# A change to a kernel

A Trainium2 kernel in raw Bass for eight cores. Each change is traced through the code before it is run; then its result is given, and at the end why.

## The inputs

From the reference program:

~~~python
kernel_name = 'mk_xattn_seq_d4_seqx_r4_b9c2e9'
~~~

The reference program's inputs, by name, type and shape, before any split over the cores:

~~~text
x: float32 [8, 256, 256]
ctx_768: float32 [8, 77, 192]
mask_BxS2_if1: int32 [8, 77]
L0_xattn_ln1_g: float32 [256]
L0_xattn_ln1_b: float32 [256]
L0_xattn_ln2_g: float32 [256]
L0_xattn_ln2_b: float32 [256]
L0_xattn_ln3_g: float32 [256]
L0_xattn_ln3_b: float32 [256]
L0_xattn_sa_wq: float32 [256, 1024]
L0_xattn_sa_wk: float32 [256, 1024]
L0_xattn_sa_wv: float32 [256, 1024]
L0_xattn_sa_wo: float32 [1024, 256]
L0_xattn_sa_bo: float32 [256]
L0_xattn_ca_wq: float32 [256, 1024]
L0_xattn_ca_wk: float32 [192, 1024]
L0_xattn_ca_wv: float32 [192, 1024]
L0_xattn_ca_wo: float32 [1024, 256]
L0_xattn_ca_bo: float32 [256]
L0_xattn_ff_w1: float32 [256, 2048]
L0_xattn_ff_b1: float32 [2048]
L0_xattn_ff_w2: float32 [1024, 256]
L0_xattn_ff_b2: float32 [256]
L1_xattn_wq1: float32 [1024, 256]
L1_xattn_wk1: float32 [1024, 256]
L1_xattn_wv1: float32 [1024, 256]
L1_xattn_wo1: float32 [256, 1024]
L1_xattn_bo1: float32 [256]
L1_xattn_wq2: float32 [1024, 256]
L1_xattn_wk2: float32 [1024, 192]
L1_xattn_wv2: float32 [1024, 192]
L1_xattn_wo2: float32 [256, 1024]
L1_xattn_bo2: float32 [256]
L1_xattn_w_geglu: float32 [2048, 256]
L1_xattn_b_geglu: float32 [2048]
L1_xattn_w_ffout: float32 [256, 1024]
L1_xattn_b_ffout: float32 [256]
L1_xattn_ln1_g: float32 [256]
L1_xattn_ln1_b: float32 [256]
L1_xattn_ln2_g: float32 [256]
L1_xattn_ln2_b: float32 [256]
L1_xattn_ln3_g: float32 [256]
L1_xattn_ln3_b: float32 [256]
L2_xattn_Wq: float32 [256, 2048]
L2_xattn_Wk: float32 [192, 2048]
L2_xattn_Wv: float32 [192, 2048]
L2_xattn_Wo: float32 [2048, 256]
L2_xattn_gamma: float32 [256]
L2_xattn_beta: float32 [256]
L3_xattn_ln1_g: float32 [256]
L3_xattn_ln1_b: float32 [256]
L3_xattn_ln2_g: float32 [256]
L3_xattn_ln2_b: float32 [256]
L3_xattn_ln3_g: float32 [256]
L3_xattn_ln3_b: float32 [256]
L3_xattn_Wq1: float32 [256, 1024]
L3_xattn_Wk1: float32 [256, 1024]
L3_xattn_Wv1: float32 [256, 1024]
L3_xattn_Wo1: float32 [1024, 256]
L3_xattn_bo1: float32 [256]
L3_xattn_Wq2: float32 [256, 1024]
L3_xattn_Wk2: float32 [192, 1024]
L3_xattn_Wv2: float32 [192, 1024]
L3_xattn_Wo2: float32 [1024, 256]
L3_xattn_bo2: float32 [256]
L3_xattn_Wff1: float32 [256, 2048]
L3_xattn_bff1: float32 [2048]
L3_xattn_Wff2: float32 [1024, 256]
L3_xattn_bff2: float32 [256]
~~~

## The kernel

This version passes the check below. Parts that the changes do not touch are left out, as marked.

~~~python
import numpy as np
import concourse.bass as bass
from concourse import mybir
F32 = mybir.dt.float32
F32R = mybir.dt.float32r
I32 = mybir.dt.int32
ALU = mybir.AluOpType
ACT = mybir.ActivationFunctionType
AX = mybir.AxisListType
P = 128
NCORES = 8
SEQ, DM = 256, 256
NKEY, DCTX = 77, 192
KEYP = NKEY + 1
HEADS, DH = 16, 64
DATT = HEADS * DH
SCALE = DH ** -0.5
PAIRS = HEADS // 2
DFF = 4 * DM
FFT = DFF // P
MHEADS, MDH = 8, 256
MPAIRS = MHEADS // 2
MSCALE = MDH ** -0.5
JT = SEQ // P
KT = DM // P
CROWS, CT = 96, DCTX // 96
CHUNK = 1024
NSLOT = 12
NSTAGE = 5
NWHOLE = 6
EPS = 1e-5
MASKED = 2.0 ** 127
BLOCKS = 3
PHASES = [("self", 0), ("cross", 0), ("ff", 0), ("self", 1), ("cross", 1), ("ff", 1), ("masked", 0),
# ... lines 35 to 41 stand in the diff
CHUNKS_OF = {
    "self": ["QK0", "V0", "QK1", "V1", "O0", "QK2", "QK3", "O1"],
    "cross": ["Q0", "O0", "Q1", "O1"],
    "ff": ["GA0", "GA1", "D0", "GA2", "GA3", "D1"],
    "masked": [],
}
CONTEXT = ["K0", "V0", "K1", "V1"]
SPLIT_NAMES = [(_g, _n) for _g, (_kind, _) in enumerate(PHASES) for _n in CHUNKS_OF[_kind]]
WHOLE_NAMES = []
for _g in (1, 2, 4, 5):
    if PHASES[_g][0] == "cross":
        WHOLE_NAMES += [(_g, _n) for _n in CONTEXT]
    WHOLE_NAMES += [(_g, f"{FOLD_NAMES[FOLD_AFTER[_g]]}{_u}") for _u in range(MPAIRS)]
WHOLE_NAMES += [(EARLY_CONTEXT, _n) for _n in CONTEXT]
WHOLE_AFTER = {11: 1, 12: 1, 13: 1, 14: 1, 15: 1, 16: 1, 20: 1, 22: 2, 23: 1, 25: 1, 26: 3, 31: 4, 39: 3, 40: 1, 44: 3, 48: 3}
STREAM = []
for _n, _name in enumerate(SPLIT_NAMES):
    STREAM.append(_name)
    _done = sum(WHOLE_AFTER[_k] for _k in WHOLE_AFTER if _k < _n)
    STREAM += WHOLE_NAMES[_done:_done + WHOLE_AFTER.get(_n, 0)]
# ... lines 62 to 70 left out
def rows_of(i):
    g, name = STREAM[i]
    return CROWS if name[:2] in ("MK", "MV") or (PHASES[g][0] == "cross" and name[0] in "KV") else P
def build(nc, x_in, w_in, ctx_in, mask_in, ln_in, ffb_in, bias_in, mln_in, out):
# ... lines 75 to 80 left out
    X = sb("X", [P, JT, DM])
# ... lines 82 to 84 left out
    lnT = sb("lnT", [P, 2, BLOCKS * 3, KT])
    ffb = sb("ffb", [P, BLOCKS, 2 * FFT])
    bias = sb("bias", [P, 2, DM])
    mln = sb("mln", [P, 2, DM])
# ... lines 89 to 92 left out
    xhat = sb("xhat", [P, JT, DM])
    xT = xhat[:, :, :].rearrange("p j d -> p (j d)").rearrange("p (k t) -> p k t", k=KT)
    hTh, hTl = sb("hTh", [P, KT, SEQ], F32R), sb("hTl", [P, KT, SEQ], F32R)
    kT = sb("kT", [P, PAIRS, 2, KEYP])
    foldT, mkT = sb("foldT", [P, 2 * MHEADS, KEYP]), sb("mkT", [P, 2 * MHEADS, KEYP])
    W32 = sb("W32", [P, NWHOLE, CHUNK])
    qkh, qkl = sb("qkh", [P, 2, 512], F32R), sb("qkl", [P, 2, 512], F32R)
    qkT = sb("qkT", [P, 2, 512])
    V = sb("V", [P, JT, HEADS, DH])
    mv_ = V[0:KEYP, :, :, :].rearrange("p j i d -> p (j i d)")
    Vc = sb("Vc", [NKEY, HEADS, DH])
    prob = sb("prob", [P, 2, 512])
    negmax = sb("negmax", [P, 2, 4])
    probT = sb("probT", [P, 2, 512])
    sums, rsum = sb("sums", [P, 2, 4]), sb("rsum", [P, 2, 4])
    oTh, oTl = sb("oTh", [P, 2, SEQ], F32R), sb("oTl", [P, 2, SEQ], F32R)
    ctx = sb("ctx", [CROWS, CT, KEYP])
    maskint = sb("maskint", [1, NKEY], I32)
    mask32 = sb("mask32", [1, 2, KEYP])
    maskrow = sb("maskrow", [1, 2, KEYP], F32R)
    ones32, ones = sb("ones32", [1, P]), sb("ones", [1, P], F32R)
    warm = sb("warm", [P, 2])
    bankS = [ps("S0"), ps("S1")]
# ... lines 116 to 121 stand in the diff
                "last": [bankO, bankQ, bankT[0], bankA]}
    valuebank = [bankT[0], bankT[1], bankO, bankA]
    gatebank, upbank = [bankT[0], bankT[1], bankQ], [bankS[0], bankS[1], bankM]
    maskedbank = [bankM, bankT[1]]
    keybank = [bankQ, bankO]
    qkbank = [bankQ, bankM]
    x_loaded = [sem("x_loaded0"), sem("x_loaded1")]
    ln_loaded, ctx_loaded, ffb_loaded, mask_loaded, mln_loaded = [
        sem(n) for n in ("ln_loaded", "ctx_loaded", "ffb_loaded", "mask_loaded", "mln_loaded")]
    consts_made, mask_ready, warm_made = sem("consts_made"), sem("mask_ready"), sem("warm_made")
    keys_zeroed, eps_made = sem("keys_zeroed"), sem("eps_made")
    stage_loaded = [sem(f"stage_loaded{i}") for i in range(NSTAGE)]
    first_half_loaded = sem("first_half_loaded")
    scalar_high, vector_split, pool_split = sem("scalar_high"), sem("vector_split"), sem("pool_split")
    pool_high = sem("pool_high")
    bias_loaded = [sem("bias_loaded0"), sem("bias_loaded1")]
    ctx_padded = sem("ctx_padded")
    whole_loaded = [sem(f"whole_loaded{i}") for i in range(NWHOLE)]
    xT_by_act, xT_by_dve = sem("xT_by_act"), sem("xT_by_dve")
    stored = sem("stored")
    x_done, xb_done = sem("x_done"), sem("xb_done")
# ... lines 143 to 147 left out
    fold_ready, fold_done = sem("fold_ready"), sem("fold_done")
    S = {}
    for kind, names in {
        "self": "qk_ready qk_high qk_split v_ready v_by_act v_by_dve s_ready max_ready exp_done sum_inv p_norm "
                "pT_ready pT_by_act pT_by_dve o_ready o_high o_split o_step",
        "cross": "k_ready k_copied v_ready v_copied q_ready q_copied s_ready "
                 "max_ready exp_done sum_inv p_norm pT_ready pT_copied o_ready o_high o_split o_step",
        "ff": "a_ready g_ready gelu_done f_ready f_high f_split f_step",
        "masked": "s_ready max_ready exp_done sum_inv p_norm pT_ready pT_copied o_step r_ready y_ready",
    }.items():
        S[kind] = {n: sem(f"{kind}_{n}") for n in names.split()}
    went_on = {nc.gpsimd.engine: sem("pool_went_on"), nc.vector.engine: sem("dve_went_on")}
    def after(eng, semaphore, count):
        if count > 0:
            eng.wait_ge(semaphore, count)
    def hold(eng, semaphore, count):
        eng.wait_ge(semaphore, count)
        eng.sem_inc(went_on[eng.engine], 1)
    def norms(g):
        return sum(PHASES[i][0] != "masked" for i in range(g + 1))
    def released(i):
        g, name = STREAM[i]
        kind, blk = PHASES[g]
        s, n = S[kind], int(name[-1])
        if name[0] == "M":
            return fold_ready, MPAIRS * FOLD_AFTER[g] + n + 1
# ... lines 174 to 176 left out
        if kind == "cross":
            return {"Q": (s["q_ready"], PAIRS * blk + 4 * n + 4), "K": (s["k_ready"], 2 * blk + n + 1),
                    "V": (s["v_ready"], 2 * blk + n + 1), "O": (s["o_step"], PAIRS * blk + 4 * n + 4)}[name[0]]
        return {"G": (s["a_ready"], FFT * blk + 2 * n + 2), "D": (s["f_step"], FFT * blk + 4 * n + 4)}[name[0]]
# ... lines 181 to 184 left out
    def low(i):
# ... lines 186 to 192 left out
    def arrive(pe, g, name):
        i = INDEX[g, name]
        if i in WHOLE:
            pe.wait_ge(whole_loaded[NTH[i] % NWHOLE], 16 * (NTH[i] // NWHOLE + 1))
        else:
            pe.wait_ge(*split_of(i))
    def w_tile(g, name, lo, n):
        i = INDEX[g, name]
        return high(i)[:, lo:lo + n], low(i)[:, lo:lo + n]
# ... lines 202 to 207 left out
    def product_early(pe, terms, late, high_there, low_there, starts=(0,), between=lambda: None):
        low_passes = []
        for n, (o, lhs, rhs, _) in enumerate(terms):
            if n < len(high_there):
                pe.wait_ge(*high_there[n])
            nc.tensor.matmul(o, lhs[0], rhs[0], start=(n in starts), stop=False, skip_group_check=True)
            nc.tensor.matmul(o, *((lhs[1], rhs[0]) if late else (lhs[0], rhs[1])), start=False, stop=False,
                             skip_group_check=True)
        between()
        for n, (o, lhs, rhs, last) in enumerate(terms):
            if n < len(low_there):
                pe.wait_ge(*low_there[n])
            low_passes.append(nc.tensor.matmul(o, *((lhs[0], rhs[1]) if late else (lhs[1], rhs[0])), start=False,
                                               stop=last, skip_group_check=True))
        return low_passes
    hT = [(hTh[:, k, :], hTl[:, k, :]) for k in range(KT)]
    def hT_there(g):
        return [[(hTh_by_act, norms(g)), (hTh_by_dve, norms(g))],
                [(hT_ready, KT * (norms(g) - 1) + k + 1) for k in range(KT)]]
    def hT_tokens(j):
        return [(hTh[:, k, j * P:(j + 1) * P], hTl[:, k, j * P:(j + 1) * P]) for k in range(KT)]
    def turnbank(g):
        return {"self": (bankM, bankS[1]), "cross": (bankT[0], bankT[1]), "ff": (bankM, bankQ),
                "masked": (bankM, bankT[1])}[PHASES[g][0]]
    def pe_turn_x(pe, g):
        masked = PHASES[g][0] == "masked"
        for _ in range(IDLE_PRODUCTS.get(g, 0)):
            nc.tensor.matmul(bankM[:, 0:P], ident[:, :], ident[:, :], start=True, stop=True)
        source = X if masked else xhat
        for k in range(KT):
            for j in range(JT):
                if k == 0:
                    if masked:
# ... lines 241 to 248 stand in the diff
                    t.then_inc(xT_ready, 1)
    def weigh_pair(pe, s, p, bank, heads, keys, values, there, at=0):
        for k, v in enumerate(values):
            for hh in range(2):
                if k == 0 and hh < len(there):
                    pe.wait_ge(*there[hh])
                m = nc.tensor.matmul(bank[hh * DH:(hh + 1) * DH, at:at + SEQ], v[:, 2 * p + hh, :],
                                     probT[0:keys, heads[hh][0], heads[hh][1] + k * SEQ:heads[hh][1] + (k + 1) * SEQ],
                                     start=(k == 0), stop=(k == len(values) - 1), skip_group_check=True)
        m.then_inc(s["o_ready"], 1)
    def o_project(pe, s, g, r, p):
        if p % 4 == 0:
            arrive(pe, g, f"O{p // 4}")
        if p == 0:
            after(pe, x_done, JT * g)
        rhs = w_tile(g, f"O{p // 4}", (p % 4) * DM, DM)
        terms = [(accum[:, j, :], [o[:, p % 2, j * P:(j + 1) * P] for o in (oTh, oTl)], rhs, p == PAIRS - 1)
                 for j in range(JT)]
        product_early(pe, terms, 0, [(s["o_high"], PAIRS * r + p + 1)], [(s["o_split"], PAIRS * r + p + 1)],
                      starts=(0,) if p == 0 else ())[-1].then_inc(s["o_step"], 1)
    def pairbank(g, p):
        return bankO if (g, p) == (0, 1) else bankQ
    def pe_self(pe, g):
        s, r = S["self"], PHASES[g][1]
        def qk(p):
            if p % 2 == 0 and INDEX[g, f"QK{p // 2}"] != BY_SCALAR[0]:
                arrive(pe, g, f"QK{p // 2}")
            if p > 0:
                pe.wait_ge(s["qk_split"], PAIRS * r + p)
            if p == 0:
                after(pe, fold_done, folded_before(g) - 1)
                if g + 1 == EARLY_CONTEXT:
                    pe.wait_ge(S["cross"]["k_copied"], 2 * r + 1)
            terms = [(bankQ[:, half * SEQ:(half + 1) * SEQ],
                      w_tile(g, f"QK{p // 2}", half * 512 + k * 256 + (p % 2) * P, P), hT[k], k == KT - 1)
                     for k in range(KT) for half in range(2)]
            there = [[signal for signal in part for half in range(2)] for part in hT_there(g)] if p == 0 else ((), ())
            product_early(pe, terms, 1, *there)[-1].then_inc(s["qk_ready"], 1)
        def first_pairs():
            def term(p, half, k, q, h, **kw):
                return nc.tensor.matmul(pairbank(g, p)[:, half * SEQ:(half + 1) * SEQ],
                                        w_tile(g, "QK0", half * 512 + k * 256 + p * P, P)[q], hT[k][h],
                                        skip_group_check=True, **kw)
            high_there, low_there = hT_there(g)
            for half in range(2):
                pe.wait_ge(scalar_high, half + 1)
                for k in range(KT):
                    if half == 0:
                        pe.wait_ge(*high_there[k])
                    for p in range(2):
                        term(p, half, k, 0, 0, start=(half == 0 and k == 0), stop=False)
            for k in range(KT):
                pe.wait_ge(*low_there[k])
                for p in range(2):
                    for half in range(2):
                        term(p, half, k, 0, 1, start=False, stop=False)
            for half in range(2):
                pe.wait_ge(vector_split, half + 1)
                for p in range(2):
                    for k in range(KT):
                        m = term(p, half, k, 1, 0, start=False, stop=(k == KT - 1))
                    if half == 1:
# ... lines 311 to 316 stand in the diff
                pe.wait_ge(scalar_high, 2 * BY_SCALAR.index(INDEX[g, f"V{half}"]) + 2)
                if n == 2:
                    pe.wait_ge(s["qk_split"], 2)
                w = [w_tile(g, f"V{half}", k * 512, 512) for k in range(KT)]
                for m, (h, q) in enumerate(((0, 0), (1, 0), (0, 1))):
                    for j in range(JT):
                        for k in range(KT):
                            if m == 2 and j == 0 and k == 0:
                                arrive(pe, g, f"V{half}")
                            v = nc.tensor.matmul(valuebank[n + j][:, :], hT_tokens(j)[k][h], w[k][q],
                                                 start=(m == 0 and k == 0), stop=(m == 2 and k == KT - 1),
                                                 skip_group_check=True)
                        if m == 2:
                            v.then_inc(s["v_ready"], 1)
                return
            if j == 0:
                arrive(pe, g, f"V{half}")
            if n == 2 and g + 1 == EARLY_CONTEXT:
                pe.wait_ge(S["cross"]["k_copied"], 2 * r + 2)
            if n == 3:
                after(pe, fold_done, folded_before(g))
            for k in range(KT):
                m = product(valuebank[n][:, :], hT_tokens(j)[k], w_tile(g, f"V{half}", k * 512, 512),
                            start=(k == 0), stop=(k == KT - 1))
            m.then_inc(s["v_ready"], 1)
        def scores(p):
            pe.wait_ge(s["qk_high"], PAIRS * r + p + 1)
            if p == 0:
                after(pe, fold_done, folded_before(g))
                if g + 1 == EARLY_CONTEXT:
                    pe.wait_ge(S["cross"]["v_copied"], 2 * r + 2)
# ... lines 348 to 351 left out
            for n, (q, k) in enumerate(((qkh, qkh), (qkl, qkh), (qkh, qkl))):
# ... lines 353 to 360 left out
        def turn(h):
# ... lines 362 to 366 left out
            for k in range(JT):
                for j in range(JT):
                    t = nc.tensor.transpose(bankT[h % 2][:, k * SEQ + j * P:k * SEQ + (j + 1) * P],
# ... lines 370 to 372 left out
        def weigh(p):
            after(pe, s["o_split"], PAIRS * r + p)
# ... lines 375 to 377 left out
            there = [(s[n], PAIRS * r + p + 1) for n in ("pT_by_act", "pT_by_dve")]
            weigh_pair(pe, s, p, bankO, [(0, 0), (1, 0)], P, [V[:, j, :, :] for j in range(JT)], there)
        if g == 0:
            first_pairs()
        else:
            qk(0)
        values(0)
        values(1)
        scores(0)
        if g > 0:
            qk(1)
        values(2)
        values(3)
        for p in range(PAIRS):
            if p + 1 < PAIRS:
                scores(p + 1)
            turn(2 * p)
            if p == PAIRS - 1:
                o_project(pe, s, g, r, PAIRS - 3)
            turn(2 * p + 1)
            if p + 2 < PAIRS:
# ... lines 399 to 406 stand in the diff
        o_project(pe, s, g, r, PAIRS - 1)
        if g + 1 != EARLY_CONTEXT:
            cross_values(pe, g + 1, 0, (1, 2, 3))
            cross_keys(pe, g + 1, 1)
        if g + 1 in FOLD_AFTER:
            fold_unit(pe, g + 1, 0, (0,))
        pe_turn_x(pe, g + 1)
        if g + 1 in FOLD_AFTER:
            fold_unit(pe, g + 1, 0, (1,))
    def cross_keys(pe, g, half):
        s, r = S["cross"], PHASES[g][1]
        arrive(pe, g, f"K{half}")
        if r == 0 and half == 0:
            pe.wait_ge(ctx_loaded, 16)
            pe.wait_ge(ctx_padded, 1)
        for i in range(4):
            for c in range(CT):
                m = nc.tensor.matmul(keybank[half][:, i * KEYP:(i + 1) * KEYP],
                                     whole_tile(g, f"K{half}", c * 512 + i * P, P), ctx[:, c, :],
# ... lines 426 to 432 stand in the diff
            arrive(pe, g, f"V{half}")
        for q in quarters:
            n, c = q // CT * SEQ, q % CT
            m = nc.tensor.matmul(cross_valuebank(g, half)[0:NKEY, n:n + SEQ], ctx[:, c, 0:NKEY],
                                 whole_tile(g, f"V{half}", c * 512 + n, SEQ), start=(c == 0), stop=(c == CT - 1))
        if 3 in quarters:
            m.then_inc(s["v_ready"], 1)
    def pe_cross(pe, g):
        s, r = S["cross"], PHASES[g][1]
        def query(p):
            if p % 4 == 0:
                arrive(pe, g, f"Q{p // 4}")
# ... lines 445 to 452 stand in the diff
            if p >= 2:
                pe.wait_ge(s["p_norm"], PAIRS * r + p - 1)
            if p == 0 and g in FOLD_AFTER:
                pe.wait_ge(fold_done, folded_before(g) + 1)
            if p == 1:
                pe.wait_ge(s["v_copied"], 2 * r + 1)
            u = p % 2
            pe.wait_ge(s["q_copied"], PAIRS * r + p + 1)
            for j in range(JT):
                m = nc.tensor.matmul(bankS[u][:, j * 2 * KEYP:(j + 1) * 2 * KEYP], qkT[:, u, j * P:(j + 1) * P],
                                     kT[:, p, :, :].rearrange("p e c -> p (e c)"), start=True, stop=True)
            m.then_inc(s["s_ready"], 1)
        def turn(p):
            pe.wait_ge(s["p_norm"], PAIRS * r + p + 1)
            if p >= 2:
                pe.wait_ge(s["pT_copied"], PAIRS * r + p - 1)
            turn_quad(p % 2, bankT[p % 2]).then_inc(s["pT_ready"], 1)
        def weigh(p):
            after(pe, s["o_split"], PAIRS * r + p - p % 2)
            if p == 0:
                pe.wait_ge(s["v_copied"], 2 * r + 2)
# ... lines 474 to 481 stand in the diff
        if g != EARLY_CONTEXT:
            pe.wait_ge(x_done, JT * g)
            cross_values(pe, g, 1)
        query(3)
        for a in range(0, PAIRS, 2):
            for p in (a, a + 1):
                if p + 2 < PAIRS:
                    scores(p + 2)
                turn(p)
            for p in (a, a + 1):
                if p + 4 < PAIRS:
                    query(p + 4)
            last = a + 2 == PAIRS
            for p in (a, a + 1):
                if p >= 2:
                    o_project(pe, s, g, r, p - 2)
                if last:
                    weigh(p)
            for p in (a, a + 1):
                if not last:
                    weigh(p)
        o_project(pe, s, g, r, PAIRS - 2)
        o_project(pe, s, g, r, PAIRS - 1)
        pe_fold(pe, g)
    def query_bank(p):
        return qkbank[p % 2][:, 0:SEQ]
# ... lines 508 to 513 left out
    def folded_before(g):
        return MPAIRS * sum(i < g for i in FOLD_AFTER)
    def fold_bank(g, u):
        return foldbank["last" if g + 1 == MASKED_PHASE else PHASES[g][0]][u]
    def fold_unit(pe, g, u, parts=(0, 1)):
        stage_ = FOLD_AFTER[g]
        name = f"{FOLD_NAMES[stage_]}{u}"
        if 0 in parts:
            arrive(pe, g, name)
        bank = fold_bank(g, u)
        if bank is bankA:
            pe.wait_ge(x_done, JT * (g + 1))
        if stage_ > 0 and stage_ != 2:
            pe.wait_ge(fold_done, MPAIRS * (stage_ - 1) + u + 1)
# ... lines 528 to 534 left out
        elif stage_ == 1:
            for k in range(KT):
                for hh in range(2):
                    i = 2 * k + hh
                    for d in range(2):
                        m = nc.tensor.matmul(bank[:, i * KEYP:(i + 1) * KEYP],
                                             whole_tile(g, name, (2 * hh + d) * DM + k * P, P),
                                             foldT[:, 4 * u + 2 * hh + d, :], start=(d == 0), stop=(d == 1))
        else:
            for hh in range(2):
                for d in range(2):
                    m = nc.tensor.matmul(bank[0:KEYP, hh * DM:(hh + 1) * DM], foldT[:, 4 * u + 2 * hh + d, :],
                                         whole_tile(g, name, (2 * hh + d) * DM, DM), start=(d == 0), stop=(d == 1))
        if 1 in parts:
            m.then_inc(fold_ready, 1)
    def pe_fold(pe, g):
        ahead = MPAIRS - 2 if g + 1 == MASKED_PHASE else MPAIRS - 1
# ... lines 552 to 554 left out
        if g + 1 < len(PHASES):
            pe_turn_x(pe, g + 1)
        if g in FOLD_AFTER:
            for u in range(ahead, MPAIRS):
                fold_unit(pe, g, u)
    def pe_ff(pe, g):
        s, r = S["ff"], PHASES[g][1]
        def up(i):
            if i % 2 == 0:
                arrive(pe, g, f"GA{i // 2}")
            after(pe, s["f_split"], FFT * r + i - 2)
            if i < 2:
                after(pe, fold_done, folded_before(g) - 1 + i)
            terms = [(bank[i % 3][:, 0:SEQ], w_tile(g, f"GA{i // 2}", half * 512 + k * 256 + (i % 2) * P, P), hT[k],
                      k == KT - 1) for half, bank in enumerate((gatebank, upbank)) for k in range(KT)]
            if i == 0:
                there = [[signal for signal in part for half in range(2)] for part in hT_there(g)]
                low = product_early(pe, [terms[half * KT + k] for k in range(KT) for half in range(2)], 1, *there,
                                    starts=(0, 1))
                low[-2].then_inc(s["g_ready"], 1)
            else:
                low = product_early(pe, terms[:KT], 1, (), ()) + product_early(pe, terms[KT:], 1, (), ())
                low[KT - 1].then_inc(s["g_ready"], 1)
            low[-1].then_inc(s["a_ready"], 1)
        def down(i):
            if i % 4 == 0:
                arrive(pe, g, f"D{i // 4}")
# ... lines 582 to 591 stand in the diff
            up(i)
            down(i - 2)
        if g in FOLD_AFTER:
            fold_unit(pe, g, 0)
        down(FFT - 2)
        down(FFT - 1)
        pe_fold(pe, g)
    def pe_masked(pe, g):
        s = S["masked"]
        def scores(u):
            if u == 0:
                pe.wait_ge(fold_done, MPAIRS * 2)
            for j in range(JT):
                o = scorebank[u][:, j * 2 * KEYP:(j + 1) * 2 * KEYP]
                for k in range(KT):
                    if u == 0 and j == 0:
                        pe.wait_ge((xT_by_act, xT_by_dve)[k], 1)
                    m = nc.tensor.matmul(o, xT[:, k, j * P:(j + 1) * P],
                                         mkT[:, 4 * u + 2 * k:4 * u + 2 * k + 2, :].rearrange("p i c -> p (i c)"),
                                         start=False, stop=(k == KT - 1), skip_group_check=True)
            m.then_inc(s["s_ready"], 1)
        def turn(u):
# ... lines 614 to 616 left out
            after(pe, s["pT_copied"], u - 1)
            turn_quad(u % 2, maskedbank[u % 2]).then_inc(s["pT_ready"], 1)
        def weigh(u):
            if u == 0:
                pe.wait_ge(fold_done, MPAIRS * 4)
            pe.wait_ge(s["pT_copied"], u + 1)
            for j in range(JT):
                for hh in range(2):
                    i = quad_of(j, hh)
                    m = nc.tensor.matmul(accum[:, j, :], probT[0:NKEY, u % 2, i * P:(i + 1) * P],
                                         mv_[0:NKEY, (2 * u + hh) * MDH:(2 * u + hh + 1) * MDH],
                                         start=(u == 0 and j == 0 and hh == 0), stop=(u == MPAIRS - 1 and hh == 1),
                                         skip_group_check=True)
            m.then_inc(s["o_step"], 1)
        def mask(u):
            if u == 0:
                pe.wait_ge(mask_ready, 3)
            if u == 2:
                pe.wait_ge(fold_done, MPAIRS * 3 + 2)
            for j in range(JT):
                nc.tensor.matmul(scorebank[u][:, j * 2 * KEYP:(j + 1) * 2 * KEYP], ones[:, :],
                                 maskrow[:, :, :].rearrange("p e c -> p (e c)"), start=(j == 0), stop=False,
                                 skip_group_check=True)
        for u in range(MPAIRS):
            mask(u)
# ... lines 642 to 647 stand in the diff
                scores(u + 3)
            if u >= 1:
# ... lines 650 to 656 stand in the diff
        cross_values(pe, EARLY_CONTEXT, 1, (2, 3))
    def copy(o, i):
        return nc.scalar.activation(o, i, ACT.Copy)
    def act_split(act, i, halves_=range(2)):
        for half in halves_:
            if i == SPLIT[0] and half == 0:
                act.wait_ge(first_half_loaded, 16)
            else:
                act.wait_ge(*stage_arrival(i))
            part = slice(half * CHUNK // 2, (half + 1) * CHUNK // 2)
            copy(high(i)[:, part], staged(i)[:, part]).then_inc(scalar_high, 1)
    def act_xhat(act, g):
        act.wait_ge(xhat_centred, norms(g))
        act.wait_ge(rstd_ready, g + 1)
        nc.scalar.activation(xhat[:, 1, :], xhat[:, 1, :], ACT.Copy, scale=rstd[:, 1:2]).then_inc(xhat_by_act, 1)
    def act_hT_high(act, g, between=lambda: None):
        n = norms(g)
        act.wait_ge(xT_ready, KT * g + 1)
        gain, offset = gain_of(g, 0)
# ... lines 676 to 682 left out
    def act_x_copy(act, g):
        act.wait_ge(xT_ready, KT * g + 1)
        copy(xT[:, 0, :], turnbank(g)[0][:, 0:SEQ]).then_inc(xT_by_act, 1)
    def act_o_high(act, s, r, p, bank=bankO):
        act.wait_ge(s["o_ready"], PAIRS * r + p + 1)
        after(act, s["o_step"], PAIRS * r + p - 1)
        copy(oTh[:, p % 2, :], bank[:, 0:SEQ]).then_inc(s["o_high"], 1)
    def act_bias(act, g):
        n = norms(g) + 1
        if PHASES[g][0] != "masked" and n < norms(len(PHASES) - 1):
            after(act, xb_done, n - 1)
            act.dma_start(bias[:, n % 2, :], bias_in[n:n + 1, :].partition_broadcast(P)).then_inc(bias_loaded[n % 2], 16)
    def act_k_copy(act, r, half):
        s = S["cross"]
# ... lines 697 to 702 left out
    def act_cross_v(act, g, half):
        s, r = S["cross"], PHASES[g][1]
        act.wait_ge(s["v_ready"], 2 * r + half + 1)
        copy(Vc[:, 8 * half:8 * half + 8, :], bank_pairs(cross_valuebank(g, half), NKEY)).then_inc(s["v_copied"], 1)
    def act_self(act, g):
        s, r = S["self"], PHASES[g][1]
        c = S["cross"]
        def qk_high(p):
            act.wait_ge(s["qk_ready"], PAIRS * r + p + 1)
            after(act, s["s_ready"], PAIRS * r + p - 1)
            bank = pairbank(g, p)
            nc.scalar.activation(qkh[:, p % 2, 0:SEQ], bank[:, 0:SEQ], ACT.Copy, scale=SCALE)
            copy(qkh[:, p % 2, SEQ:512], bank[:, SEQ:512]).then_inc(s["qk_high"], 1)
# ... lines 716 to 728 left out
        def pT_copy(h):
            act.wait_ge(s["pT_ready"], HEADS * r + h + 1)
            after(act, s["o_ready"], PAIRS * r + h // 2)
            copy(probT[:, h % 2, :], bankT[h % 2][:, :]).then_inc(s["pT_by_act"], 1)
# ... lines 733 to 746 left out
        for p in range(PAIRS):
# ... lines 748 to 754 left out
            if p + 2 == PAIRS and g + 1 != EARLY_CONTEXT:
                act_k_copy(act, r, 0)
            act_o_high(act, s, r, p)
        if g + 1 != EARLY_CONTEXT:
# ... lines 759 to 761 left out
        if g + 1 != EARLY_CONTEXT:
# ... lines 763 to 774 left out
    def act_cross(act, g):
        s, r = S["cross"], PHASES[g][1]
        def q_copy(p):
            act.wait_ge(s["q_ready"], PAIRS * r + p + 1)
            after(act, s["s_ready"], PAIRS * r + p - 1)
            nc.scalar.activation(qkT[:, p % 2, 0:SEQ], query_bank(p), ACT.Copy, scale=SCALE)\
                .then_inc(s["q_copied"], 1)
        def exps(p):
            act.wait_ge(s["max_ready"], PAIRS * r + p + 1)
            for j in range(JT):
                e = exp_tiles(p % 2, bankS[p % 2], j)
            e.then_inc(s["exp_done"], 1)
        def group_high(a):
            act.wait_ge(s["o_ready"], PAIRS * r + a + 2)
            after(act, s["o_step"], PAIRS * r + a)
            copy(oTh[:, :, :].rearrange("p u t -> p (u t)"), bankO[:, :]).then_inc(s["o_high"], 2)
# ... lines 791 to 795 left out
        if g != EARLY_CONTEXT:
# ... lines 797 to 820 left out
    def act_fold_copy(act, g, u):
        stage_ = FOLD_AFTER[g]
        act.wait_ge(fold_ready, MPAIRS * stage_ + u + 1)
# ... lines 824 to 830 left out
        i.then_inc(fold_done, 1)
    def act_fold(act, g, before_last=lambda: None, table=None):
# ... lines 833 to 838 left out
        if folds and PHASES[g][0] != "cross":
# ... lines 840 to 846 left out
        elif g + 1 < len(PHASES):
# ... lines 848 to 852 left out
    def act_ff(act, g):
        s, r = S["ff"], PHASES[g][1]
        if r == 0:
            act.wait_ge(ffb_loaded, 16)
        def gelu(i):
            act.wait_ge(s["g_ready"], FFT * r + i + 1)
            after(act, s["f_ready"], FFT * r + i - 1)
            nc.scalar.activation(prob[:, i % 2, 0:SEQ], gatebank[i % 3][:, 0:SEQ], ACT.Gelu,
                                 bias=ffb[:, r, FFT + i:FFT + i + 1]).then_inc(s["gelu_done"], 1)
        def f_high(i):
            act.wait_ge(s["f_ready"], FFT * r + i + 1)
            after(act, s["f_step"], FFT * r + i - 1)
            copy(qkh[:, i % 2, 0:SEQ], upbank[i % 3][:, 0:SEQ]).then_inc(s["f_high"], 1)
        for i in range(FFT):
            gelu(i)
            f_high(i)
        act_fold(act, g, table=ACT.Exp if g + 1 < len(PHASES) else None)
        act_bias(act, g)
    def act_masked(act, g):
        s = S["masked"]
# ... lines 873 to 877 left out
        for u in range(MPAIRS):
            exps(u)
        act_k_copy(act, BLOCKS - 1, 0)
        act_cross_v(act, EARLY_CONTEXT, 0)
# ... lines 882 to 884 left out
        act_cross_v(act, EARLY_CONTEXT, 1)
    def minus(o, a, high_):
        return nc.vector.tensor_tensor(o, a, high_.bitcast(F32), ALU.subtract)
    def dve_split(dve, i, halves_=range(2)):
        for half in halves_:
            dve.wait_ge(scalar_high, 2 * BY_SCALAR.index(i) + half + 1)
            part = slice(half * CHUNK // 2, (half + 1) * CHUNK // 2)
            minus(low(i)[:, part], staged(i)[:, part], high(i)[:, part]).then_inc(vector_split, 1)
    def dve_stats(dve, n, written):
        for j in range(JT):
            hold(dve, *written(j))
            nc.vector.bn_stats(bnst[:, j, 0:6], X[:, j, :]).then_inc(bn_ready, 1)
# ... lines 897 to 900 left out
    def dve_xhat(dve, g):
        nc.vector.tensor_scalar(xhat[:, 1, :], X[:, 1, :], mv[:, 1, 0:1], None, ALU.subtract).then_inc(xhat_centred, 1)
        dve.wait_ge(rstd_ready, g + 1)
        nc.vector.tensor_scalar(xhat[:, 0, :], X[:, 0, :], mv[:, 0, 0:1], rstd[:, 0:1],
                                ALU.subtract, ALU.mult).then_inc(xhat_ready, 1)
    def gain_of(g, k):
        kind, blk = PHASES[g]
        row = blk * 3 + ("self", "cross", "ff").index(kind)
        return lnT[:, 0, row, k:k + 1], lnT[:, 1, row, k:k + 1]
    def gain_of(g, k):
        kind, blk = PHASES[g]
        row = blk * 3 + ("self", "cross", "ff").index(kind)
        return lnT[:, 0, row, k:k + 1], lnT[:, 1, row, k:k + 1]
    def dve_hT_low(dve, g):
        n = norms(g)
        first, second = [bank[:, 0:SEQ] for bank in turnbank(g)]
        dve.wait_ge(xT_ready, KT * (g + 1))
        nc.vector.tensor_scalar(hTh[:, 1, :], second, *gain_of(g, 1), ALU.mult, ALU.add).then_inc(hTh_by_dve, 1)
        dve.wait_ge(hTh_by_act, n)
        nc.vector.tensor_scalar(first, first, *gain_of(g, 0), ALU.mult, ALU.add).then_inc(hT32_by_dve, 1)
# ... lines 921 to 924 left out
    def dve_norm_into(dve, g):
        if PHASES[g][0] == "masked":
            dve.wait_ge(xT_ready, KT * (g + 1))
            nc.vector.tensor_copy(xT[:, 1, :], turnbank(g)[1][:, 0:SEQ]).then_inc(xT_by_dve, 1)
        else:
            dve_stats(dve, g, lambda j: (x_done, JT * (g - 1) + j + 1))
            dve_xhat(dve, g)
            dve_hT_low(dve, g)
    def dve_mask(dve):
        dve.wait_ge(mask_loaded, 16)
        dve.wait_ge(consts_made, 2)
        for e in range(2):
            i = nc.vector.tensor_scalar(mask32[:, e, 0:NKEY], maskint[:, :], 0.0, 1.0, ALU.not_equal, ALU.subtract)
        i.then_inc(mask_ready, 1)
        dve.wait_ge(mask_ready, 1)
        nc.vector.tensor_scalar(maskrow[:, :, :], mask32[:, :, :], MASKED, None, ALU.mult).then_inc(mask_ready, 1)
        nc.vector.tensor_copy(ones[:, :], ones32[:, :]).then_inc(mask_ready, 1)
    def dve_o_low(dve, s, r, p, bank=bankO):
        dve.wait_ge(s["o_high"], PAIRS * r + p + 1)
        minus(oTl[:, p % 2, :], bank[:, 0:SEQ], oTh[:, p % 2, :]).then_inc(s["o_split"], 1)
    def dve_residual(dve, g, step, count):
# ... lines 946 to 952 stand in the diff
        def maxima(h):
            dve.wait_ge(s["s_ready"], PAIRS * r + h // 2 + 1)
            nc.vector.tensor_reduce(negmax[:, h % 2, 0:JT], headbank[h % 3][:, :].rearrange("p (j k) -> p j k", j=JT),
                                    AX.X, ALU.max, negate=True).then_inc(s["max_ready"], 1)
        def v_copy(n):
            half, j = n // 2, n % 2
            dve.wait_ge(s["v_ready"], 4 * r + n + 1)
            nc.vector.tensor_copy(value_columns(P, j, half), bank_pairs(valuebank[n], P)).then_inc(s["v_by_dve"], 1)
        def normalise(h):
            u, at = h // 2 % 2, slice(2 * (h % 2), 2 * (h % 2) + 2)
            dve.wait_ge(s["exp_done"], HEADS * r + h + 1)
            nc.vector.reciprocal(rsum[:, u, at], sums[:, u, at]).then_inc(s["sum_inv"], 1)
            dve.wait_ge(s["sum_inv"], HEADS * r + h + 1)
            after(dve, s["pT_ready"], HEADS * r + h - 1)
            nc.vector.tensor_tensor(prob[:, h % 2, :].rearrange("p (j k) -> p j k", j=JT),
                                    headbank[h % 3][:, :].rearrange("p (j k) -> p j k", j=JT),
                                    rsum[:, u, at].unsqueeze(2).broadcast_to([P, JT, SEQ]), ALU.mult)\
                .then_inc(s["p_norm"], 1)
        def pT_copy(h):
            dve.wait_ge(s["pT_ready"], HEADS * r + h + 1)
            after(dve, s["o_ready"], PAIRS * r + h // 2)
            nc.vector.tensor_copy(probT[:, h % 2, :], bankT[h % 2][:, :]).then_inc(s["pT_by_dve"], 1)
        def qk_low(p):
            dve.wait_ge(s["qk_high"], PAIRS * r + p + 1)
            bank = pairbank(g, p)
            nc.vector.scalar_tensor_tensor(qkl[:, p % 2, 0:SEQ], bank[:, 0:SEQ], SCALE, qkh[:, p % 2, 0:SEQ].bitcast(F32),
                                           ALU.mult, ALU.subtract)
            minus(qkl[:, p % 2, SEQ:512], bank[:, SEQ:512], qkh[:, p % 2, SEQ:512]).then_inc(s["qk_split"], 1)
# ... lines 981 to 1007 left out
        dve_stats(dve, g + 1, lambda j: (x_done, JT * g + j + 1))
# ... lines 1009 to 1014 left out
    def dve_cross(dve, g):
        s, r = S["cross"], PHASES[g][1]
        def maxima(p):
            dve.wait_ge(s["s_ready"], PAIRS * r + p + 1)
            nc.vector.tensor_reduce(negmax[:, p % 2, :], bank_quad(bankS[p % 2]), AX.X, ALU.max, negate=True)\
                .then_inc(s["max_ready"], 1)
        def pT_copy(p):
            after(dve, s["o_ready"], PAIRS * r + p - 1)
            pT_copy_quad(dve, s, PAIRS * r, p, bankT[p % 2])
        def normalise(p):
            after(dve, s["pT_ready"], PAIRS * r + p - 1)
            normalise_quad(dve, s, PAIRS * r, p, bankS[p % 2])
        def group_low(a):
            dve.wait_ge(s["o_high"], PAIRS * r + a + 2)
            minus(oTl[:, :, :].rearrange("p u t -> p (u t)"), bankO[:, :], oTh[:, :, :].rearrange("p u t -> p (u t)"))                .then_inc(s["o_split"], 2)
# ... lines 1030 to 1058 left out
    def dve_ff(dve, g):
        s, r = S["ff"], PHASES[g][1]
        def gate(i):
            dve.wait_ge(s["a_ready"], FFT * r + i + 1)
            dve.wait_ge(s["gelu_done"], FFT * r + i + 1)
            a = upbank[i % 3][:, 0:SEQ]
            nc.vector.scalar_tensor_tensor(a, a, ffb[:, r, i:i + 1], prob[:, i % 2, 0:SEQ], ALU.add, ALU.mult)\
                .then_inc(s["f_ready"], 1)
        def f_low(i):
            dve.wait_ge(s["f_high"], FFT * r + i + 1)
            minus(qkl[:, i % 2, 0:SEQ], upbank[i % 3][:, 0:SEQ], qkh[:, i % 2, 0:SEQ]).then_inc(s["f_split"], 1)
        for i in range(FFT):
            gate(i)
            f_low(i)
        dve_residual(dve, g, s["f_step"], FFT * (r + 1))
        if g + 1 < len(PHASES):
            dve_norm_into(dve, g + 1)
    def dve_masked(dve, g):
        s = S["masked"]
        def maxima(u):
# ... lines 1079 to 1081 left out
            nc.vector.tensor_reduce(negmax[:, u % 2, :], bank_quad(scorebank[u]), AX.X, ALU.max, negate=True)\
                .then_inc(s["max_ready"], 1)
        def normalise(u):
            after(dve, s["pT_ready"], u - 1)
            normalise_quad(dve, s, 0, u, scorebank[u])
        def pT_copy(u):
            after(dve, s["o_step"], u - 1)
# ... lines 1089 to 1094 left out
        for u in range(MPAIRS):
# ... lines 1096 to 1098 left out
            if u + 2 < MPAIRS:
                normalise(u + 2)
        dve.wait_ge(s["o_step"], MPAIRS)
        for j in range(JT):
            nc.vector.tensor_tensor(X[:, j, :], accum[:, j, :], X[:, j, :], ALU.add).then_inc(s["r_ready"], 1)
        dve_stats(dve, g, lambda j: (s["r_ready"], j + 1))
        dve.wait_ge(mln_loaded, 32)
        for j in range(JT):
            hold(dve, ln_stats, JT * g + j + 1)
            nc.vector.scalar_tensor_tensor(X[:, j, :], X[:, j, :], mv[:, j, 0:1], mln[:, 0, :], ALU.subtract, ALU.mult)\
                .then_inc(s["y_ready"], 1)
        dve.wait_ge(rstd_ready, g + 1)
        for j in range(JT):
            dve.wait_ge(s["y_ready"], j + 1)
            nc.vector.scalar_tensor_tensor(X[:, j, :], X[:, j, :], rstd[:, j:j + 1], mln[:, 1, :], ALU.mult, ALU.add)\
                .then_inc(x_done, 1)
        dve_stats(dve, g + 1, lambda j: (x_done, JT * g + j + 1))
# ... lines 1116 to 1120 left out
    def pool_bias(pool, g):
# ... lines 1122 to 1124 left out
        nc.gpsimd.tensor_tensor(X[:, :, :], X[:, :, :], bias[:, n % 2:n % 2 + 1, :].broadcast_to([P, JT, DM]), ALU.add)\
            .then_inc(xb_done, 1)
    def pool_stream(pool, g, chunks, between):
        if PHASES[g][0] != "masked":
            hold(pool, xhat_ready, norms(g))
        for n, i in enumerate(chunks):
# ... lines 1131 to 1140 left out
            nc.gpsimd.tensor_tensor(low(i), staged(i), high(i).bitcast(F32), ALU.subtract).then_inc(pool_split, 1)
        if len(chunks) <= 2:
            between()
    def pool_between(pool, g):
        kind = PHASES[g][0]
        if kind != "masked":
            pool_bias(pool, g)
    PE = {"self": pe_self, "cross": pe_cross, "ff": pe_ff, "masked": pe_masked}
    ACTE = {"self": act_self, "cross": act_cross, "ff": act_ff, "masked": act_masked}
    DVE = {"self": dve_self, "cross": dve_cross, "ff": dve_ff, "masked": dve_masked}
    x_tiles = x_in.rearrange("(t p) d -> p t d", p=P)
    out_tiles = out.rearrange("(t p) d -> p t d", p=P)
    with nc.Block() as block:
        @block.sync
        def _(sp):
            sp.dma_start(X[:, 0, :], x_tiles[:, 0, :]).then_inc(x_loaded[0], 16)
# ... lines 1157 to 1175 left out
            for j in range(JT):
                sp.wait_ge(x_done, JT * (len(PHASES) - 1) + j + 1)
                sp.dma_start(out_tiles[:, j, :], X[:, j, :]).then_inc(stored, 16)
            sp.wait_ge(stored, 16 * JT)
        @block.gpsimd
        def _(pool):
# ... lines 1182 to 1190 left out
            for g, (kind, _) in enumerate(PHASES):
# ... lines 1192 to 1198 left out
        def _(act):
            act.dma_start(X[:, 1, :], x_tiles[:, 1, :]).then_inc(x_loaded[1], 16)
# ... lines 1201 to 1209 left out
            for g, (kind, _) in enumerate(PHASES):
                ACTE[kind](act, g)
        @block.vector
        def _(dve):
# ... lines 1214 to 1216 left out
            nc.vector.memset(bnst[:, :, 8:9], DM * EPS).then_inc(eps_made, 1)
# ... lines 1218 to 1225 left out
            for g, (kind, _) in enumerate(PHASES):
                DVE[kind](dve, g)
        @block.tensor
        def _(pe):
# ... lines 1230 to 1234 left out
            for _ in range(WARM_PRODUCTS):
                nc.tensor.matmul(bankS[0][:, 0:P], ident[:, :], ident[:, :], start=True, stop=True)
            for g, (kind, _) in enumerate(PHASES):
# ... lines 1238 to 1241 left out
def chunks_of_phase(kind, w):
# ... lines 1243 to 1253 left out
    if kind == "cross":
# ... lines 1255 to 1264 left out
    if kind == "masked":
        for u in range(MPAIRS):
# ... lines 1267 to 1271 left out
def kernel(**inputs):
# ... lines 1273 to 1281 left out
    for blk, (pre, (ns, turned)) in enumerate(names.items()):
        w = [a[pre + n].T if turned else a[pre + n] for n in ns]
        parts["self", blk] = chunks_of_phase("self", dict(zip("qkvo", w[0:4])))
        parts["cross", blk] = chunks_of_phase("cross", dict(zip("qkvo", w[4:8])))
        parts["ff", blk] = chunks_of_phase("ff", {"up": w[8], "down": w[9]})
    folds = chunks_of_phase("masked", {n: a[f"L2_xattn_W{n}"] for n in "qkvo"})
    w = np.stack([folds[n] if n[0] == "M" else parts[PHASES[g]][n] for g, n in STREAM])
    blocks = ("L0_xattn_", "L1_xattn_", "L3_xattn_")
    ln = np.stack([np.stack([a[f"{pre}ln{i}_{c}"] for pre in blocks for i in (1, 2, 3)]) for c in "gb"])
    ln = ln.reshape(2, BLOCKS * 3, KT, P).transpose(3, 0, 1, 2)
    ffb = np.stack([a["L0_xattn_ff_b1"], a["L1_xattn_b_geglu"], a["L3_xattn_bff1"]])
    ffb = ffb.reshape(BLOCKS, 2 * FFT, P).transpose(2, 0, 1)
# ... lines 1294 to 1306 left out
    out = nc.dram_tensor("out", (SEQ, DM), F32, kind="ExternalOutput").ap()
# ... lines 1308 to 1310 left out
~~~

## The check

Each version is built for the chip and then run in the instruction-level simulator with its race detector on. The run must end, and the outputs must be finite and agree with the reference within bounds. A version can fail by a data race, a semaphore race, a deadlock, NaN or inf, wrong values, a read of memory that it has not written, or a refusal by the build. The simulator fills memory that was never written with NaN and refuses most reads of bytes that still belong to an earlier tile.

## Change 1, to the kernel above

~~~diff
--- before.py
+++ after.py
@@ -35,7 +35,7 @@
           ("self", 2), ("cross", 2), ("ff", 2)]
 MASKED_PHASE = 6
 WARM_PRODUCTS = 5
-IDLE_PRODUCTS = {8: 13, 9: 13}
+IDLE_PRODUCTS = {8: 17, 9: 17}
 EARLY_CONTEXT = MASKED_PHASE + 2
 FOLD_AFTER = {1: 0, 2: 1, 4: 2, 5: 3}
 FOLD_NAMES = ("MK", "MQ", "MV", "MO")
@@ -116,6 +116,8 @@
     bankT = [ps("T0"), ps("T1")]
     bankQ, bankO, bankM, bankA = ps("Q"), ps("O_ps"), ps("M"), ps("A")
     accum = bankA[:, :].rearrange("p (j d) -> p j d", j=JT)
+    def down_sum(g, j):
+        return bankO[:, 0:DM] if g == len(PHASES) - 1 and j == 1 else accum[:, j, :]
     scorebank = [bankS[0], bankS[1], bankQ, bankO]
     headbank = [bankS[0], bankS[1], bankM]
     foldbank = {"cross": [bankS[0], bankT[0], bankS[0], bankS[1]], "ff": [bankO, bankQ, bankS[0], bankA],
@@ -241,8 +243,6 @@
                         pe.wait_ge(x_done, JT * (g - 1) + j + 1)
                     else:
                         pe.wait_ge((xhat_ready, xhat_by_act)[j], norms(g))
-                if k == 1 and g + 1 == EARLY_CONTEXT:
-                    pe.wait_ge(S["cross"]["v_copied"], 2 * PHASES[EARLY_CONTEXT][1] + 1)
                 t = nc.tensor.transpose(turnbank(g)[k][:, j * P:(j + 1) * P], source[:, j, k * P:(k + 1) * P],
                                         ident[:, :])
                 if j == JT - 1:
@@ -311,6 +311,8 @@
                         m.then_inc(s["qk_ready"], 1)
         def values(n):
             half, j = n // 2, n % 2
+            if n == 0 and g + 1 == EARLY_CONTEXT:
+                pe.wait_ge(S["cross"]["v_copied"], 2 * r + 1)
             if g == 0:
                 if j == 1:
                     return
@@ -399,8 +401,10 @@
                 qk(p + 2)
             elif p + 2 == PAIRS and g + 1 != EARLY_CONTEXT:
                 cross_keys(pe, g + 1, 0)
-            if p >= 1 and p != PAIRS - 2:
+            if p >= 1 and p < PAIRS - 3 or p == PAIRS - 1:
                 o_project(pe, s, g, r, p - 1)
+            elif p == (PAIRS - 2 if g + 1 == EARLY_CONTEXT else PAIRS - 3):
+                o_project(pe, s, g, r, PAIRS - 4)
             weigh(p)
         if g + 1 != EARLY_CONTEXT:
             cross_values(pe, g + 1, 0, (0,))
@@ -426,7 +430,9 @@
                                      start=(c == 0), stop=(c == CT - 1))
         m.then_inc(s["k_ready"], 1)
     def cross_valuebank(g, half):
-        return bankS[1] if half == 0 else bankS[0] if g == EARLY_CONTEXT else bankA
+        if g == EARLY_CONTEXT:
+            return (bankT[0], bankS[0])[half]
+        return (bankS[1], bankA)[half]
     def cross_values(pe, g, half, quarters=range(4)):
         s, r = S["cross"], PHASES[g][1]
         if 0 in quarters:
@@ -445,8 +451,15 @@
             after(pe, s["q_copied"], PAIRS * r + p - 1)
             terms = [(query_bank(p), w_tile(g, f"Q{p // 4}", k * 512 + (p % 4) * P, P), hT[k], k == KT - 1)
                      for k in range(KT)]
-            low = product_early(pe, terms, 1, *(hT_there(g) if p == 0 else ((), ())))
-            low[-1].then_inc(s["q_ready"], 1)
+            product_early(pe, terms, 1, (), ())[-1].then_inc(s["q_ready"], 1)
+        def first_queries():
+            arrive(pe, g, "Q0")
+            after(pe, s["q_copied"], PAIRS * r)
+            terms = [(query_bank(p), w_tile(g, "Q0", k * 512 + p * P, P), hT[k], k == KT - 1)
+                     for p in range(2) for k in range(KT)]
+            low = product_early(pe, terms, 1, *hT_there(g), starts=(0, KT))
+            for p in range(2):
+                low[KT * p + KT - 1].then_inc(s["q_ready"], 1)
         def scores(p):
             if p in (0, PAIRS // 2):
                 pe.wait_ge(s["k_copied"], 2 * r + 1 + p // (PAIRS // 2))
@@ -474,8 +487,7 @@
                 pe.wait_ge(s["k_copied"], 2 * r + 2)
             weigh_pair(pe, s, p, bankM if p == PAIRS - 1 else bankO, [(p % 2, 0), (p % 2, SEQ)], NKEY, [Vc[:, :, :]],
                        [(s["pT_copied"], PAIRS * r + p + 1)], 0 if p == PAIRS - 1 else p % 2 * SEQ)
-        query(0)
-        query(1)
+        first_queries()
         scores(0)
         query(2)
         scores(1)
@@ -582,10 +594,15 @@
             if i == 0:
                 after(pe, x_done, JT * g)
             rhs = w_tile(g, f"D{i // 4}", (i % 4) * DM, DM)
-            terms = [(accum[:, j, :], [f[:, i % 2, j * P:(j + 1) * P] for f in (qkh, qkl)], rhs, i == FFT - 1)
+            terms = [(down_sum(g, j), [f[:, i % 2, j * P:(j + 1) * P] for f in (qkh, qkl)], rhs, i == FFT - 1)
                      for j in range(JT)]
-            product_early(pe, terms, 0, [(s["f_high"], FFT * r + i + 1)], [(s["f_split"], FFT * r + i + 1)],
-                          starts=(0,) if i == 0 else ())[-1].then_inc(s["f_step"], 1)
+            there = (s["f_high"], FFT * r + i + 1), (s["f_split"], FFT * r + i + 1)
+            if (g, i) == (len(PHASES) - 1, FFT - 1):
+                for j in range(JT):
+                    product_early(pe, terms[j:j + 1], 0, there[0:1], there[1:2], starts=())[-1].then_inc(s["f_step"], 1)
+                return
+            product_early(pe, terms, 0, there[0:1], there[1:2],
+                          starts=() if i > 0 else (0, 1) if g == len(PHASES) - 1 else (0,))[-1].then_inc(s["f_step"], 1)
         up(0)
         up(1)
         for i in range(2, FFT):
@@ -642,6 +659,7 @@
         scores(0)
         scores(1)
         scores(2)
+        cross_values(pe, EARLY_CONTEXT, 0, (0,))
         for u in range(MPAIRS):
             turn(u)
             if u + 3 < MPAIRS:
@@ -650,7 +668,7 @@
                 weigh(u - 1)
         weigh(MPAIRS - 1)
         cross_keys(pe, EARLY_CONTEXT, 0)
-        cross_values(pe, EARLY_CONTEXT, 0)
+        cross_values(pe, EARLY_CONTEXT, 0, (1, 2, 3))
         cross_keys(pe, EARLY_CONTEXT, 1)
         cross_values(pe, EARLY_CONTEXT, 1, (0, 1))
         pe_turn_x(pe, g + 1)
@@ -946,7 +964,9 @@
         dve.wait_ge(step, count)
         dve.wait_ge(xb_done, norms(g))
         for j in range(JT):
-            nc.vector.tensor_tensor(X[:, j, :], accum[:, j, :], X[:, j, :], ALU.add).then_inc(x_done, 1)
+            if j == 1 and g == len(PHASES) - 1:
+                dve.wait_ge(step, count + 1)
+            nc.vector.tensor_tensor(X[:, j, :], down_sum(g, j), X[:, j, :], ALU.add).then_inc(x_done, 1)
     def dve_self(dve, g):
         s, r = S["self"], PHASES[g][1]
         c = S["cross"]
~~~

### Trace

1. Hunks in order.
 - `IDLE_PRODUCTS` 13 to 17 for phases 8 and 9: matmuls into `bankM[:, 0:P]`.
 - `down_sum`: phase 9, j=1 moves from `bankA` to `bankO[:, 0:DM]`.
 - `pe_turn_x`: drops the k=1 wait on `v_copied` 5 for g=7.
 - `values`: gains that wait at n=0, g=7.
 - `pe_self`: `o_project` placement for p=5, 6.
 - `cross_valuebank`: for g=8, half 0 moves from `bankS[1]` to `bankT[0]`; half 1 stays `bankS[0]`.
 - `first_queries` merges queries 0 and 1.
 - `down`: starts, and a split last step with an extra `f_step`.
 - `pe_masked`: quarter 0 of the early values moves ahead of the turn loop.
 - `dve_residual`: reads `down_sum`, waits `count + 1` for j=1.

2. Idle products. For g=9 they follow `o_project(PAIRS - 1)`, which waits on `o_split` for pair 7, so the readers of `bankM` are finished. For g=8 the last self head in `bankM` is h=14 (14%3=2), and `turn(14)` comes earlier on the tensor queue after its normalisation. Four more products change nothing. Closed.

3. `down_sum`. Phase 9 uses T0, T1, Q for gates and S0, S1, M for ups, so `bankO` is free of them. Its last readers, in cross phase 8, precede `o_split`, then `o_step`, then the residual, then `x_done`. `after(pe, x_done, JT * g)` waits 18 before the first product. At i=0 `starts` is `(0, 1)`: each output is first in its own bank, so each clears its own bits. The Trainium skill's PSUM page says `first_mm` clears the whole bank in the written quadrants; the two sums no longer share one, so neither clears the other. The slice is [128, 256], like `accum[:, j, :]`. Closed.

4. `f_step`. For r=2, steps 0 to 6 bring it to 23. The last step issues j=0 (24), then j=1 (25). The Vector engine waits `FFT * (r + 1)` = 24, reads `bankA`, then waits 25 and reads `bankO`. While it reads `bankA`, the tensor engine writes only `bankO`. Does 24 release D1 early? D1 is the last split name, index 53, so no later split load reuses it. `f_high(7)` waits 22. Closed.

5. `pe_self` order. For g other than 7: p=1..4 give projections 0..3, p=5 gives 4, p=7 gives 5 and 6, then 7: as before. For g=7, projection 4 moves to p=6. `weigh(5)` waits `o_split` base+5; high part 4 waits `o_step` base+3, supplied by projections 0..2. High part 5 waits base+4, supplied by projection 3. At p=6 projection 4 precedes `weigh(6)`; high part 6 waits base+5, supplied. High part 7 waits base+6, supplied by projection 5. `oTh[:, 0]` is not overwritten before projection 4 completes. No cycle and no lost buffer.

6. `first_queries`. Terms are (p0,k0), (p0,k1), (p1,k0), (p1,k1); `starts` = 0 and 2, in banks Q and M. The high and low signals gate terms 0 and 1, which cover both k before p=1 is met on the same queue. The `q_ready` increments sit on low passes 1 and 3, each the last for its bank. The wait `PAIRS * r` is the stronger of the two old ones. Query 2 onwards keeps its own waits. Closed.

7. Wait moved from `pe_turn_x(7)`. `bankS[1]` no longer holds early values. Its masked scores are read before `p_norm`, which `turn(1)` needs, well before the transposes. `bankT[0]` is next written in phase 7 by `values(0)`, after `qk(0)` in `bankQ`; the new wait there is 2*2+1 = 5, which `act_cross_v(act, EARLY_CONTEXT, 0)` supplies at the end of `act_masked`. Closed.

8. Early quarter 0, the accumulation. It writes `bankT[0][0:77, 0:256]` with c=0, start set, stop clear. Masked turns use `maskedbank = [bankM, bankT[1]]`, so nothing in the turn loop touches `bankT[0]`. Quarter 1 then adds and stops; quarter 2 starts at column 256 after quarter 1. The sum is right in itself. The `V0` chunk is whole number 25, slot 1, whose predecessor MV3 is released by `fold_ready` 12, in phase 4. The split-side load progress rests on omitted lines; nothing printed makes it depend on masked turns.

9. Who used `bankT[0]` last before quarter 0? `fold_bank(5, u)` takes the "last" list: `[bankO, bankQ, bankT[0], bankA]`. So unit 2 of stage 3 is written in `bankT[0]`, and `act_fold_copy` reads it, raising `fold_done` to 4*3+2+1 = 15. In `pe_fold(5)`, `ahead` is 2, so units 2 and 3 are issued after `pe_turn_x(pe, 6)`.

10. Does anything hold quarter 0 until `fold_done` 15? The tensor queue from there: all `mask(u)`, where u=2 waits `MPAIRS * 3 + 2` = 14 (units 0 and 1, banks O and Q, which are score banks 3 and 2); `scores(0)` waits 8 and `xT_by_act`, `xT_by_dve` at 1; scores 1 and 2 wait nothing more; then `cross_values(pe, EARLY_CONTEXT, 0, (0,))`, whose only wait is `arrive` on `V0`. The wait for 16 is in `weigh(0)`, after quarter 0. The exponentials, which follow the fold copies on the Scalar queue, are awaited only in the turn loop, again later. The old place, after `weigh(MPAIRS - 1)`, was behind all of them.

11. Could `xT_by_act` cover copy 2? Only if `act_x_copy` is issued after it in `act_fold`, whose lines are omitted. The tensor queue issues the transposes for that copy before unit 2, and the masked phase needs it first, so copying x first is the order that fits. Then fold copy 2 reads `bankT[0]` with nothing ordering it before the quarter-0 write. The Trainium skill's PSUM page calls a tensor-engine write and a ScalarE read in one bank and quadrant at once a collision that the chip does not arbitrate. Tensor-queue order fixes only fold write before quarter-0 write, not the Scalar read between them.

12. Ranking. Everything else closes. The remaining fault is the write of `bankT[0]` in `pe_masked` guarded by `fold_done` 14 where 15 is needed; it depends on the unseen Scalar order. The forecast is a data race on `bankT[0]` between the early values and the copy of fold unit 2, with a pass if that copy precedes the x copy.

Verdict before the run: it fails with a data race (chance of passing: 37 in 100).

### Result

The version failed with a data race.

~~~text
PsumBankConflict: PSUM bank conflict (core 0): PE WRITE(T0) and the earlier Activation READ(T0) both use PSUM bank 2, partitions 0-31, and nothing orders them: the earlier instruction is Activation instruction #323 and engine PE is only synchronized with Activation instructions through #322.
Prior Instruction I-1259 : ACT Activation wait:S[fold_ready]>=15 out=[dt.float32@V_set+1024:[[2048, 78], [1, 512]]] in=[dt.float32@T0_set:[[512, 78], [1, 512]], 0, 1, 0] func=ActivationFunctionType.Copy  update:S[fold_done]++1
Current Instruction I-4951 :  PE Matmult wait:S[whole_loaded1]>=80 out=[dt.float32@T0_set:[[512, 77], [1, 256]]] in=[dt.float32@W32_set+1024:[[6144, 96], [1, 256]], dt.float32@ctx_set:[[156, 96], [1, 77]]] start_tensor_calc=True stop_tensor_calc=False tile_size=(128, 128) tile_position=(0, 0) 
~~~

## Trying a fix

Steps 9 to 11 found this fault. Activation #323, waiting `fold_ready` 15, is the copy of unit 2 out of T0; the tensor engine has followed Scalar only through #322. I-4951 is quarter 0. The repair must supply `fold_done` 4*3+3 = 15 just before it.

~~~diff
--- before.py
+++ after.py
@@ -660,4 +660,5 @@
         scores(1)
         scores(2)
+        pe.wait_ge(fold_done, MPAIRS * 3 + 3)
         cross_values(pe, EARLY_CONTEXT, 0, (0,))
         for u in range(MPAIRS):
~~~

Count 15 is raised by the copy that reads `bankT[0]`, so quarter 0 then follows that read. Unit 2 is issued earlier on the tensor queue, and its copy stands ahead of the masked exponentials on the Scalar queue, so no cycle appears. The load wait of I-4951 was evidently met, which speaks against a deadlock there. The remaining risk is a later fault that this stop hid; the moved `v_copied` wait and the split last step both recount well. Chance of passing: 88 in 100.

The patched version passed the check.

The run confirms that waiting for `fold_done` 15 removes the report and adds no deadlock; a chip was not used. The patch cures the fault. It gives up only quarter 0 starting before the unit 2 copy ends, and keeps its place ahead of the turn loop. That the copy waits for nothing later rested partly on left-out lines. The other hunks passed together, none tested alone. The printed lines show no second place to mend.

## Why change 1 failed

The deciding rule is in the message and on the Trainium skill's PSUM page: accesses by two engines to one bank and quadrant need an order between them. Before change 1, half 0 of the early values went to `bankS[1]`, after `weigh(MPAIRS - 1)` and so behind the wait for 16 in `weigh(0)`.

That page says the chip does not arbitrate and colliding reads mostly return wrong data. A chip is exposed when the two overlap in time, and also when the write lands before the copy has read those columns, since the copy then takes the new values. Whether either happens on a chip was not run.

The trace in hindsight. The verdict before the run was right, and its cause is the reported one. Steps 9 and 10 decided it.

Step 11 rested on omitted `act_fold` lines, and the message settles its doubt: the copy comes after the last Activation instruction that the tensor engine had waited for. The conditional pass in step 12 falls with it.

Step 8 holds: V0 as whole number 25, slot 1, gives 16*(25//6+1) = 80, the message's wait. The patched version passes with the other hunks of change 1 unchanged, which agrees with steps 2 to 7 in the simulator.

To carry over. When a PSUM write is moved earlier or into another bank, find the last accesses to that bank by other engines. Then check that each is ordered before the new write, either by a wait for the count that it raises or through a chain of other waits.
